# A change to a kernel

A Trainium2 kernel in raw Bass. Each change is traced through the code before it is run; then its result is given, and at the end why.

## The inputs

From the reference program:

~~~python
kernel_name = 'mk_adj_resnorm_d1_adj_r2_423bc6'
~~~

The reference program's inputs, by name, type and shape:

~~~text
x: float32 [16, 512, 384]
adj: float32 [16, 512, 512]
L0_gnn_wq: float32 [384, 384]
L0_gnn_bq: float32 [384]
L0_gnn_wk: float32 [384, 384]
L0_gnn_bk: float32 [384]
L0_gnn_wv: float32 [384, 384]
L0_gnn_bv: float32 [384]
L0_gnn_wo: float32 [384, 384]
L0_gnn_bo: float32 [384]
L0_gnn_w1: float32 [384, 1536]
L0_gnn_b1: float32 [1536]
L0_gnn_w2: float32 [1536, 384]
L0_gnn_b2: float32 [384]
L0_gnn_alpha1: float32 [384]
L0_gnn_gamma1: float32 [384]
L0_gnn_alpha2: float32 [384]
L0_gnn_gamma2: float32 [384]
~~~

## The kernel

This version passes the check below. Parts that the changes do not touch are left out, as marked.

~~~python
from contextlib import ExitStack
import concourse.bass as bass
from concourse import mybir
FP32 = mybir.dt.float32
FP32R = mybir.dt.float32r
ALU = mybir.AluOpType
ACT = mybir.ActivationFunctionType
P = 128
B, N, D = 16, 512, 384
H = 8
DH = D // H
F = 1536
TT = N // P
KT = D // P
JT = F // P
LAST = B - 1
EPS_RMS = 1e-6
EPS_LN = 1e-5
BIG = 3.0e38
DMA = 16
def pieces_of_head(h):
    out, f, end = [], h * DH, (h + 1) * DH
    while f < end:
        t = f // P
        n = min(end, (t + 1) * P) - f
        out.append((t, f - t * P, f - h * DH, n))
        f += n
    return out
def heads_of_tile(t):
    return [h for h in range(H) if any(p[0] == t for p in pieces_of_head(h))]
LO = 64
V_COLS = LO + DH
STACK_DMAS = [2 * len(heads_of_tile(t)) for t in range(KT)]
PAIRS = 2 * H
AHEAD = 3
SIDE = {0: ["k2"], 1: ["v0", "v1"], 2: ["v2", "v3"], 6: ["q0"], 8: ["k0"], 10: ["q1"], 12: ["k1"], 14: ["q2"]}
XT_AT = 3
PROLOGUE_USES = ["q0", "k0", "q1", "k1", "q2"]
PROJECTIONS = [f"{kind}{t}" for t in range(KT) for kind in "qk"]
SHARED_USES = [s for p in range(PAIRS) for s in ([f"pv{(p // 2 - 1) % H}"] if p % 2 else []) + SIDE.get(p, [])]
assert len(SHARED_USES) % 2 == 0
def left_out(step, b):
    if not isinstance(b, int):
        return False
    return b == 0 and step == "pv7" or b == LAST and step in PROLOGUE_USES
def batch_of(step, b):
    if step == "pv7":
        return b - 1
    return b + 1 if step in PROLOGUE_USES else b
def shared_bank(step, prologue=False):
    return (PROLOGUE_USES if prologue else SHARED_USES).index(step) % 2
def use_before(step, b):
    at = SHARED_USES.index(step)
    for s in SHARED_USES[at % 2:at:2][::-1]:
        if not left_out(s, b):
            return s, batch_of(s, b)
    if isinstance(b, int) and b == 0:
        return PROLOGUE_USES[at % 2::2][-1], 0
    s = [s for s in SHARED_USES[at % 2::2] if not left_out(s, b - 1)][-1]
    return s, batch_of(s, b - 1)
def steps_of(p, b, kinds):
    return [(s, s[:-1], int(s[-1])) for s in SIDE.get(p, []) if s[:-1] in kinds and not left_out(s, b)]
def pair_at(b, p):
    return b + p // PAIRS, p % PAIRS // 2, p % 2
def pairs_of(b, p):
    if isinstance(b, int) and not 0 <= b + p // PAIRS < B:
        return []
    return [pair_at(b, p)]
def wait_past(eng, sem, value):
    if isinstance(value, int) and value <= 0:
        return
    eng.wait_ge(sem, value)
def wait_apart(eng, sem, value, passed):
    if isinstance(value, int):
        wait_past(eng, sem, value)
    else:
        eng.compute_val(value)
        eng.wait_ge(passed, 1)
        eng.wait_ge(sem, value)
def attention_phase(nc, xT, adj, wq, bqT, wk, bkT, wv, bv, ctx_dram):
    ctx = ExitStack()
    with ctx:
        def sb(name, shape, dt=FP32):
            return ctx.enter_context(nc.sbuf_tensor(name, shape, dt))
        def pb(name, shape):
            return ctx.enter_context(nc.psum_tensor(name, shape, FP32))
        def sem(name):
            return ctx.enter_context(nc.semaphore(name))
        w_hi = {n: sb(f"w{n}_hi", [P, KT, D], FP32R) for n in "qkv"}
        w_lo = {n: sb(f"w{n}_lo", [P, KT, D], FP32R) for n in "qkv"}
        xT_raw = sb("xT_raw", [P, KT, N])
        xT_hi = sb("xT_hi", [P, KT, N], FP32R)
        xT_lo = sb("xT_lo", [P, KT, N], FP32R)
        stage = {"q": sb("stage_q", [P, 3, N], FP32R), "k": sb("stage_k", [P, 2, N], FP32R)}
        q_both = sb("q_both", [2 * DH, H, 2, N], FP32R)
        k_hl = sb("k_hl", [2 * DH, H, N], FP32R)
        v_s = sb("v_s", [P, TT, H, V_COLS], FP32R)
        adj_s = sb("adj_s", [P, TT, N])
        adj_first = sb("adj_first", [P, 2, N])
        probs = sb("probs", [P, 8, N])
        pT_hi = sb("pT_hi", [P, 2, TT, TT, P], FP32R)
        pT_lo = sb("pT_lo", [P, 2, TT, TT, P], FP32R)
        ctx_stage = sb("ctx_stage", [P, 2, N])
        bq_c = sb("bq_c", [P, KT])
        bk_c = sb("bk_c", [P, KT])
        bv_c = sb("bv_c", [P, H])
        ident = sb("ident", [P, P])
        row_max = sb("row_max", [P, 2 * TT])
        neg_max = sb("neg_max", [P, 2 * TT])
        row_sum = sb("row_sum", [P, 2 * TT])
        inv_sum = sb("inv_sum", [P, 2 * TT])
        ps_s = [pb(f"ps_s{i}", [P, N]) for i in range(2)]
        ps_t = [pb(f"ps_t{i}", [P, 2, N]) for i in range(2)]
        ps_g = [pb(f"ps_g{i}", [P, N]) for i in range(2)]
        w_loaded = {n: sem(f"w{n}_loaded") for n in "qkv"}
        consts_loaded = sem("consts_loaded")
        xT_loaded = sem("xT_loaded")
        adj_loaded = [sem(f"adj_loaded{i}") for i in range(2)]
        adj_first_loaded = sem("adj_first_loaded")
        zeroed = sem("zeroed")
        consts_ready = sem("consts_ready")
        w_step = sem("w_step")
        w_ready = {n: sem(f"w{n}_split") for n in "qkv"}
        xT_hi_done = sem("xT_hi_done")
        xT_split = sem("xT_split")
        proj_ready = sem("proj_ready")
        proj_hi = sem("proj_hi")
        proj_lo = sem("proj_lo")
        stacked = {n: [sem(f"{n}_stacked{t}") for t in range(KT)] for n in "qk"}
        v_ready = sem("v_ready")
        v_hi_done = sem("v_hi_done")
        v_lo_done = sem("v_lo_done")
        scores_ready = sem("scores_ready")
        logits_ready = sem("logits_ready")
        neg_max_ready = sem("neg_max_ready")
        exp_done = sem("exp_done")
        inv_done = sem("inv_done")
        probs_ready = [sem(f"probs_ready{i}") for i in range(2)]
        transposed = sem("transposed")
        pT_hi_done = sem("pT_hi_done")
        pT_lo_done = sem("pT_lo_done")
        pv_ready = sem("pv_ready")
        ctx_staged = sem("ctx_staged")
        ctx_stored = [sem(f"ctx_stored{i}") for i in range(2)]
        bq_scaled = sem("bq_scaled")
        def score_no(b, h, qt):
            return H * TT * b + TT * h + qt + 1
        def ring(h, qt):
            return (TT * h + qt) % 8
        def pair_no(b, h, pair):
            return 2 * H * b + 2 * h + pair + 1
        def proj_at(kind, t):
            return PROJECTIONS.index(f"{kind}{t}")
        def proj_no(b, kind, t):
            return 2 * KT * b + proj_at(kind, t) + 1
        def proj_hi_no(b, kind, t):
            q_before = sum(step[0] == "q" for step in PROJECTIONS[:proj_at(kind, t)])
            return proj_no(b, kind, t) + KT * b + q_before + (kind == "q")
        def context_at(b, p):
            return pairs_of(b, p - 2) if p % 2 else []
        block = ctx.enter_context(nc.Block())
        @block.sync
        def _(sp):
            def load_xT(b):
                sp.dma_start(xT_raw[:, :, :], xT[b].rearrange("(k p) n -> p k n", p=P)).then_inc(xT_loaded, DMA)
            def load_adj(tile, b, pair, loaded):
                rows = adj[b, 2 * pair * P:2 * (pair + 1) * P, :]
                sp.dma_start(tile, rows.rearrange("(t p) k -> p t k", p=P)).then_inc(loaded, DMA)
            def load_adj_pair(b, pair):
                wait_apart(sp, logits_ready, score_no(b - 1, H - 1, 2 * pair + 1), zeroed)
                load_adj(adj_s[:, 2 * pair:2 * pair + 2, :], b, pair, adj_loaded[pair])
            def stack_projection(b, kind, t, earlier):
                if not isinstance(earlier, int) or earlier >= 0:
                    wait_apart(sp, scores_ready, score_no(earlier, heads_of_tile(t)[-1], TT - 1), zeroed)
                sp.wait_ge(proj_lo, proj_no(b, kind, t))
                for h in heads_of_tile(t):
                    for tile, src, dst, n in pieces_of_head(h):
                        if tile != t:
                            continue
                        for part, row in enumerate((dst, DH + dst)):
                            if kind == "q":
                                to = q_both[row:row + n, h, :, :]
                                part_of = stage[kind][src:src + n, part:part + 2, :]
                            else:
                                to, part_of = k_hl[row:row + n, h, :], stage[kind][src:src + n, part, :]
                            sp.dma_start(to.bitcast(FP32), part_of.bitcast(FP32)).then_inc(stacked[kind][t], DMA)
            def store_context(b, h):
                sp.wait_ge(ctx_staged, H * b + h + 1)
                for part, row in enumerate((0, LO)):
                    sp.dma_start(ctx_dram[b, part, h * DH:(h + 1) * DH, :],
                                 ctx_stage[row:row + DH, h % 2, :]).then_inc(ctx_stored[h % 2], DMA)
            def batch(b, last=False):
                for p in range(PAIRS):
                    if p == 0 and not last:
                        sp.wait_ge(xT_split, KT * (b + 1))
                        load_xT(b + 1)
                    if p == 1 and not last:
                        wait_apart(sp, logits_ready, score_no(b, 0, 1), zeroed)
                        load_adj(adj_first[:, :, :], b + 1, 0, adj_first_loaded)
                    if p in (12, 13) and not last:
                        load_adj_pair(b + 1, p - 12)
                    for step, kind, t in steps_of(p - 1, b, "qk"):
                        of = batch_of(step, b)
                        stack_projection(of, kind, t, of - 1)
                    for of, h, _ in context_at(b, p):
                        store_context(of, h)
            wide = probs[:, :, :].rearrange("p a n -> p (a n)")
            for i, (n, w) in enumerate((("q", wq), ("k", wk), ("v", wv))):
                sp.dma_start(wide[:, i * KT * D:(i + 1) * KT * D].rearrange("p (k n) -> p k n", k=KT),
                             w.rearrange("(k p) n -> p k n", p=P)).then_inc(w_loaded[n], DMA)
                if n == "q":
                    load_xT(0)
            sp.wait_ge(zeroed, 1)
            sp.dma_start(bq_c[:, :], bqT).then_inc(consts_loaded, DMA)
            sp.dma_start(bk_c[:, :], bkT).then_inc(consts_loaded, DMA)
            sp.dma_start(bv_c[0:DH, :], bv).then_inc(consts_loaded, DMA)
            load_adj(adj_first[:, :, :], 0, 0, adj_first_loaded)
            load_adj(adj_s[:, 2:4, :], 0, 1, adj_loaded[1])
            load_adj(adj_s[:, 0:2, :], 0, 0, adj_loaded[0])
            for step in PROLOGUE_USES:
                stack_projection(0, step[0], int(step[1]), -1)
            batch(0)
            with sp.Fori(1, LAST) as b:
                batch(b)
            batch(LAST, last=True)
            store_context(LAST, H - 1)
            for par in range(2):
                sp.wait_ge(ctx_stored[par], 2 * DMA * B * H // 2)
        @block.gpsimd
        def _(pool):
            def split_xT(b, k):
                wait_apart(pool, xT_hi_done, b + 1, consts_ready)
                pool.tensor_tensor(xT_lo[:, k, :], xT_raw[:, k, :], xT_hi[:, k, :].bitcast(FP32),
                                   ALU.subtract).then_inc(xT_split, 1)
            def normalise(b, h, pair):
                at = ring(h, 2 * pair + 1)
                wait_apart(pool, inv_done, pair_no(b, h, pair), consts_ready)
                pool.tensor_scalar(probs[:, at, :], probs[:, at, :], inv_sum[:, at:at + 1], None,
                                   ALU.mult).then_inc(probs_ready[1], 1)
            def batch(b, last=False):
                for p in range(PAIRS):
                    for pair in pairs_of(b, p + AHEAD - 1):
                        normalise(*pair)
                    if p == XT_AT and not last:
                        for k in range(KT):
                            split_xT(b + 1, k)
            pool.memset(bv_c[:, :], 0.0).then_inc(zeroed, 1)
            pool.memset(v_s[:, :, :, DH:LO].bitcast(FP32), 0.0).then_inc(consts_ready, 1)
            pool.memset(ident[:, :], 0.0).then_inc(consts_ready, 1)
            pool.wait_ge(consts_ready, 2)
            pool.affine_select(out=ident[:, :], in_=ident[:, :], compare_op=ALU.not_equal, fill=1.0,
                               base=0, pattern=[[-1, P]], channel_multiplier=1).then_inc(consts_ready, 1)
            for k in range(KT):
                split_xT(0, k)
            for p in range(AHEAD - 1):
                normalise(0, p // 2, p % 2)
            batch(0)
            with pool.Fori(1, LAST) as b:
                batch(b)
            batch(LAST, last=True)
        @block.scalar
        def _(act):
            def project_hi(b, kind, t, bank):
                act.wait_ge(proj_ready, proj_no(b, kind, t))
                if t > 0:
                    act.wait_ge(stacked[kind][t - 1], DMA * STACK_DMAS[t - 1] * (b + 1))
                else:
                    wait_past(act, stacked[kind][KT - 1], DMA * STACK_DMAS[KT - 1] * b)
                bias = bq_c if kind == "q" else bk_c
                for part in (0, 2)[:1 + (kind == "q")]:
                    nc.scalar.activation(stage[kind][:, part, :], ps_g[bank][:, :], ACT.Identity,
                                         bias=bias[:, t:t + 1]).then_inc(proj_hi, 1)
            def xT_high(b):
                act.wait_ge(xT_loaded, DMA * (b + 1))
                wait_past(act, v_ready, TT * b)
                nc.scalar.activation(xT_hi[:, :, :], xT_raw[:, :, :], ACT.Copy).then_inc(xT_hi_done, 1)
            def v_hi(b, kt):
                act.wait_ge(v_ready, TT * b + kt + 1)
                wait_past(act, pv_ready, H * b)
                nc.scalar.activation(v_s[:, kt, :, 0:DH],
                                     ps_g[shared_bank(f"v{kt}")][:, 0:D].rearrange("p (h d) -> p h d", h=H),
                                     ACT.Copy)\
                  .then_inc(v_hi_done, 1)
            def exponent(b, h, qt):
                at = ring(h, qt)
                act.wait_ge(neg_max_ready, pair_no(b, h, qt // 2))
                nc.scalar.activation(probs[:, at, :], probs[:, at, :], ACT.Exp,
                                     bias=neg_max[:, at:at + 1], accum_out=row_sum[:, at:at + 1])\
                  .then_inc(exp_done, 1)
            def pT_high(b, h, pair):
                act.wait_ge(transposed, pair_no(b, h, pair))
                wait_past(act, pv_ready, H * b + h - 1)
                nc.scalar.activation(pT_hi[:, h % 2, 2 * pair:2 * pair + 2, :, :],
                                     ps_t[pair][:, :, :].rearrange("p q (k i) -> p q k i", k=TT), ACT.Copy)\
                  .then_inc(pT_hi_done, 1)
            def stage_context(b, h):
                act.wait_ge(pv_ready, H * b + h + 1)
                wait_past(act, ctx_stored[h % 2], 2 * DMA * (H // 2 * b + h // 2))
                bank = shared_bank(f"pv{h}")
                nc.scalar.activation(ctx_stage[0:V_COLS, h % 2, :], ps_g[bank][0:V_COLS, :], ACT.Identity,
                                     bias=bv_c[0:V_COLS, h:h + 1]).then_inc(ctx_staged, 1)
            def batch(b, last=False):
                for p in range(PAIRS):
                    for of, h, pair in pairs_of(b, p - 1):
                        pT_high(of, h, pair)
                    for of, h, pair in pairs_of(b, p + AHEAD):
                        exponent(of, h, 2 * pair)
                        exponent(of, h, 2 * pair + 1)
                    for of, h, _ in context_at(b, p):
                        stage_context(of, h)
                    for step, kind, t in steps_of(p, b, ("v", "q", "k")):
                        if kind == "v":
                            v_hi(b, t)
                        else:
                            project_hi(batch_of(step, b), kind, t, shared_bank(step))
                    if p == XT_AT and not last:
                        xT_high(b + 1)
            xT_high(0)
            act.wait_ge(consts_loaded, 3 * DMA)
            act.wait_ge(consts_ready, 3)
            act.wait_ge(bq_scaled, 1)
            for step in PROLOGUE_USES:
                project_hi(0, step[0], int(step[1]), shared_bank(step, prologue=True))
            for p in range(AHEAD):
                for qt in range(2 * (p % 2), 2 * (p % 2) + 2):
                    exponent(0, p // 2, qt)
            batch(0)
            with act.Fori(1, LAST) as b:
                batch(b)
            batch(LAST, last=True)
            pT_high(LAST, H - 1, 1)
            stage_context(LAST, H - 1)
        @block.vector
        def _(dve):
            def project_lo(b, kind, t, bank):
                dve.wait_ge(proj_hi, proj_hi_no(b, kind, t))
                bias = bq_c if kind == "q" else bk_c
                nc.vector.scalar_tensor_tensor(out=stage[kind][:, 1, :], in0=ps_g[bank][:, :],
                                               scalar=bias[:, t:t + 1], in1=stage[kind][:, 0, :].bitcast(FP32),
                                               op0=ALU.add, op1=ALU.subtract).then_inc(proj_lo, 1)
            def v_lo(b, kt):
                dve.wait_ge(v_hi_done, TT * b + kt + 1)
                nc.vector.tensor_tensor(v_s[:, kt, :, LO:V_COLS],
                                        ps_g[shared_bank(f"v{kt}")][:, 0:D].rearrange("p (h d) -> p h d", h=H),
                                        v_s[:, kt, :, 0:DH].bitcast(FP32), ALU.subtract).then_inc(v_lo_done, 1)
            def logits(b, h, pair):
                for qt in (2 * pair, 2 * pair + 1):
                    at = ring(h, qt)
                    rows = adj_first[:, qt, :] if h == 0 and pair == 0 else adj_s[:, qt, :]
                    wait_apart(dve, scores_ready, score_no(b, h, qt), consts_loaded)
                    if h == 0 and pair == 0:
                        wait_apart(dve, adj_first_loaded, DMA * (b + 1), consts_loaded)
                    elif h == 0 or h == 1 and pair == 0:
                        wait_apart(dve, adj_loaded[pair], DMA * (b + 1), consts_loaded)
                    wait_apart(dve, transposed, pair_no(b, h, pair) - 4, consts_loaded)
                    nc.vector.tensor_tensor_reduce(out=probs[:, at, :], in0=ps_s[qt % 2][:, :],
                                                   in1=rows, scale=1.0, scalar=-BIG,
                                                   op0=ALU.add, op1=ALU.max,
                                                   accum_out=row_max[:, at:at + 1]).then_inc(logits_ready, 1)
            def negate_max(b, h, pair):
                at = ring(h, 2 * pair)
                dve.wait_ge(logits_ready, score_no(b, h, 2 * pair + 1))
                nc.vector.tensor_scalar(neg_max[:, at:at + 2], row_max[:, at:at + 2], -1.0, None, ALU.mult)\
                    .then_inc(neg_max_ready, 1)
            def invert_sum(b, h, pair):
                at = ring(h, 2 * pair)
                dve.wait_ge(exp_done, score_no(b, h, 2 * pair + 1))
                nc.vector.reciprocal(inv_sum[:, at:at + 2], row_sum[:, at:at + 2]).then_inc(inv_done, 1)
            def normalise(b, h, pair):
                at = ring(h, 2 * pair)
                dve.wait_ge(inv_done, pair_no(b, h, pair))
                nc.vector.tensor_scalar(probs[:, at, :], probs[:, at, :], inv_sum[:, at:at + 1], None,
                                        ALU.mult).then_inc(probs_ready[0], 1)
            def pT_low(b, h, pair):
                dve.wait_ge(pT_hi_done, pair_no(b, h, pair))
                s = slice(2 * pair, 2 * pair + 2)
                nc.vector.tensor_tensor(pT_lo[:, h % 2, s, :, :].rearrange("p q k i -> p (q k i)"),
                                        ps_t[pair][:, :, :].rearrange("p q n -> p (q n)"),
                                        pT_hi[:, h % 2, s, :, :].rearrange("p q k i -> p (q k i)").bitcast(FP32),
                                        ALU.subtract).then_inc(pT_lo_done, 1)
            def batch(b, last=False):
                for p in range(PAIRS):
                    for ahead in pairs_of(b, p + AHEAD):
                        logits(*ahead)
                    for pair in pairs_of(b, p + AHEAD - 1):
                        invert_sum(*pair)
                    for ahead in pairs_of(b, p + AHEAD):
                        negate_max(*ahead)
                    for pair in pairs_of(b, p - 1):
                        pT_low(*pair)
                    for pair in pairs_of(b, p + AHEAD - 1):
                        normalise(*pair)
                    for step, kind, t in steps_of(p, b, ("v", "q", "k")):
                        if kind == "v":
                            v_lo(b, t)
                        else:
                            project_lo(batch_of(step, b), kind, t, shared_bank(step))
            wide = probs[:, :, :].rearrange("p a n -> p (a n)")
            steps = 0
            for i, n in enumerate("qkv"):
                w_raw = wide[:, i * KT * D:(i + 1) * KT * D]
                dve.wait_ge(w_loaded[n], DMA)
                if n == "q":
                    nc.vector.tensor_scalar(w_raw, w_raw, DH ** -0.5, None, ALU.mult).then_inc(w_step, 1)
                    steps += 1
                    dve.wait_ge(w_step, steps)
                hi, lo = (w[n][:, :, :].rearrange("p k n -> p (k n)") for w in (w_hi, w_lo))
                nc.vector.tensor_copy(hi, w_raw).then_inc(w_step, 1)
                steps += 1
                dve.wait_ge(w_step, steps)
                nc.vector.tensor_tensor(lo, w_raw, hi.bitcast(FP32), ALU.subtract).then_inc(w_ready[n], 1)
                if n == "q":
                    dve.wait_ge(consts_loaded, 3 * DMA)
                    nc.vector.tensor_scalar(bq_c[:, :], bq_c[:, :], DH ** -0.5, None, ALU.mult)\
                        .then_inc(bq_scaled, 1)
            dve.wait_ge(bq_scaled, 1)
            dve.wait_ge(w_ready["v"], 1)
            for step in PROLOGUE_USES:
                project_lo(0, step[0], int(step[1]), shared_bank(step, prologue=True))
            for p in range(AHEAD):
                logits(0, p // 2, p % 2)
                negate_max(0, p // 2, p % 2)
            for p in range(AHEAD - 1):
                invert_sum(0, p // 2, p % 2)
                normalise(0, p // 2, p % 2)
            batch(0)
            with dve.Fori(1, LAST) as b:
                batch(b)
            batch(LAST, last=True)
            pT_low(LAST, H - 1, 1)
        @block.tensor
        def _(pe):
            def wait_for_bank(step, b):
                user, of = use_before(step, b)
                kind, no = user[:-1], int(user[-1])
                if kind == "v":
                    pe.wait_ge(v_lo_done, TT * of + no + 1)
                elif kind == "pv":
                    pe.wait_ge(ctx_staged, H * of + no + 1)
                else:
                    pe.wait_ge(proj_lo, proj_no(of, kind, no))
            def three_passes(out, pairs, done):
                n = 0
                for (a_hi, a_lo), (b_hi, b_lo) in pairs:
                    for lhsT, rhs in ((a_hi, b_hi), (a_hi, b_lo), (a_lo, b_hi)):
                        last = nc.tensor.matmul(out, lhsT=lhsT, rhs=rhs, start=(n == 0),
                                                stop=(n == 3 * len(pairs) - 1))
                        n += 1
                last.then_inc(done, 1)
            def project(b, kind, t, bank):
                cols = slice(t * P, (t + 1) * P)
                three_passes(ps_g[bank][:, :],
                             [((w_hi[kind][:, k, cols], w_lo[kind][:, k, cols]),
                               (xT_hi[:, k, :], xT_lo[:, k, :])) for k in range(KT)], proj_ready)
            def project_v(b, kt):
                toks = slice(kt * P, (kt + 1) * P)
                three_passes(ps_g[shared_bank(f"v{kt}")][:, 0:D],
                             [((xT_hi[:, k, toks], xT_lo[:, k, toks]),
                               (w_hi["v"][:, k, :], w_lo["v"][:, k, :])) for k in range(KT)], v_ready)
            def scores(b, h, qt):
                if qt == 0:
                    for t, *_ in pieces_of_head(h):
                        pe.wait_ge(stacked["q"][t], DMA * STACK_DMAS[t] * (b + 1))
                        pe.wait_ge(stacked["k"][t], DMA * STACK_DMAS[t] * (b + 1))
                wait_past(pe, logits_ready, score_no(b, h, qt) - 2)
                toks = slice(qt * P, (qt + 1) * P)
                nc.tensor.matmul(ps_s[qt % 2][:, :], lhsT=q_both[:, h, 0, toks], rhs=k_hl[:, h, :],
                                 start=True, stop=False)
                nc.tensor.matmul(ps_s[qt % 2][:, :], lhsT=q_both[:, h, 1, toks], rhs=k_hl[:, h, :],
                                 start=False, stop=True).then_inc(scores_ready, 1)
            def transpose_probs(b, h, pair):
                for i in range(2):
                    pe.wait_ge(probs_ready[i], pair_no(b, h, pair))
                wait_past(pe, pT_lo_done, pair_no(b, h, pair) - 2)
                for j in range(2):
                    for kt in range(TT):
                        last = nc.tensor.transpose(ps_t[pair][:, j, kt * P:(kt + 1) * P],
                                                   probs[:, ring(h, 2 * pair + j), kt * P:(kt + 1) * P],
                                                   ident[:, :])
                last.then_inc(transposed, 1)
            def attend(b, h):
                if h == 0:
                    pe.wait_ge(v_lo_done, TT * b + TT)
                pe.wait_ge(pT_lo_done, pair_no(b, h, 1))
                out = ps_g[shared_bank(f"pv{h}")][0:V_COLS, :]
                for kt in range(TT):
                    v_head = v_s[:, kt, h, :]
                    for part, pT in enumerate((pT_hi[:, h % 2], pT_lo[:, h % 2])):
                        last = nc.tensor.matmul(out, lhsT=v_head, rhs=pT[:, :, kt, :],
                                                start=(kt == 0 and part == 0), stop=(kt == TT - 1 and part == 1))
                last.then_inc(pv_ready, 1)
            def batch(b, last=False):
                for p in range(PAIRS):
                    for of, h, pair in pairs_of(b, p + AHEAD):
                        scores(of, h, 2 * pair)
                        scores(of, h, 2 * pair + 1)
                    transpose_probs(b, p // 2, p % 2)
                    for of, h, _ in context_at(b, p):
                        wait_for_bank(f"pv{h}", b)
                        attend(of, h)
                    for step, kind, t in steps_of(p, b, ("v", "q", "k")):
                        wait_for_bank(step, b)
                        if kind == "v":
                            project_v(b, t)
                        else:
                            of = batch_of(step, b)
                            if t == 0 and kind == "q":
                                pe.wait_ge(xT_split, KT * (of + 1))
                            project(of, kind, t, shared_bank(step))
            pe.wait_ge(consts_ready, 3)
            pe.wait_ge(xT_split, KT)
            for i, step in enumerate(PROLOGUE_USES):
                pe.wait_ge(w_ready[step[0]], 1)
                if i >= 2:
                    pe.wait_ge(proj_lo, i - 1)
                project(0, step[0], int(step[1]), shared_bank(step, prologue=True))
            for p in range(AHEAD):
                for qt in range(2 * (p % 2), 2 * (p % 2) + 2):
                    scores(0, p // 2, qt)
            pe.wait_ge(w_ready["v"], 1)
            batch(0)
            with pe.Fori(1, LAST) as b:
                batch(b)
            batch(LAST, last=True)
            wait_for_bank("pv7", B)
            attend(LAST, H - 1)
def feed_forward_phase(nc, x, ctx_dram, wo, bo, w1, b1T, w2, b2, alpha1, gamma1, alpha2, gamma2, out):
    ctx = ExitStack()
    with ctx:
        def sb(name, shape, dt=FP32):
            return ctx.enter_context(nc.sbuf_tensor(name, shape, dt))
        def pb(name, shape):
            return ctx.enter_context(nc.psum_tensor(name, shape, FP32))
        def sem(name):
            return ctx.enter_context(nc.semaphore(name))
        BUFS = 3
        wo_hi = sb("wo_hi", [P, KT, D], FP32R)
        wo_lo = sb("wo_lo", [P, KT, D], FP32R)
        w1_hi = sb("w1_hi", [P, KT, F], FP32R)
        w1_lo = sb("w1_lo", [P, KT, F], FP32R)
        w2_hi = sb("w2_hi", [P, JT, D], FP32R)
        w2_lo = sb("w2_lo", [P, JT, D], FP32R)
        ctx_a = sb("ctx_a", [P, KT, N])
        ctx_b = sb("ctx_b", [P, KT, N])
        ctx_hi = sb("ctx_hi", [P, KT, N], FP32R)
        ctx_lo = sb("ctx_lo", [P, KT, N], FP32R)
        x1 = sb("x1", [P, TT, D])
        x1T_hi = sb("x1T_hi", [P, KT, N], FP32R)
        x1T_lo = sb("x1T_lo", [P, KT, N], FP32R)
        hidden = sb("hidden", [P, BUFS, N])
        h_hi = sb("h_hi", [P, JT, N], FP32R)
        h_lo = sb("h_lo", [P, JT, N], FP32R)
        y = sb("y", [P, TT, D])
        z = sb("z", [P, TT, D])
        squares = [sb(f"squares{i}", [P, D], mybir.dt.bfloat16) for i in range(2)]
        b1_c = sb("b1_c", [P, JT])
        bo_b = sb("bo_b", [P, D])
        b2_b = sb("b2_b", [P, D])
        alpha1_b = sb("alpha1_b", [P, D])
        gamma1_b = sb("gamma1_b", [P, D])
        alpha2_b = sb("alpha2_b", [P, D])
        gamma2_b = sb("gamma2_b", [P, D])
        ident = sb("ident2", [P, P])
        minus_half = sb("minus_half", [P, TT])
        sum_sq = [sb(f"sum_sq{i}", [P, TT]) for i in range(2)]
        mean_sq = [sb(f"mean_sq{i}", [P, TT]) for i in range(2)]
        rms = [sb(f"rms{i}", [P, TT]) for i in range(2)]
        stats = sb("stats", [P, TT, 6])
        mean_var = sb("mean_var", [P, TT, 2])
        var_eps = sb("var_eps", [P, TT])
        inv_std = sb("inv_std", [P, TT])
        ps_h = [pb(f"ps_h{i}", [P, N]) for i in range(BUFS)]
        ps_x = [pb(f"ps_x{i}", [P, N]) for i in range(KT)]
        ps_y = [pb(f"ps_y{i}", [P, N]) for i in range(2)]
        chunk_loaded = [sem(f"chunk_loaded{i}") for i in range(7)]
        chunk_hi = sem("chunk_hi")
        chunk_lo = sem("chunk_lo")
        consts_loaded = sem("consts2_loaded")
        consts_ready = sem("consts2_ready")
        ctx_loaded = sem("ctx_loaded")
        ctx_summed = sem("ctx_summed")
        ctx_hi_done = sem("ctx_hi_done")
        ctx_split = sem("ctx_split")
        x1_rows_loaded = sem("x1_rows_loaded")
        xbo_ready = sem("xbo_ready")
# ... lines 586 to 615 left out
        def flat(a):
            return a.rearrange("p a b -> p (a b)")
        JC = JT // 3
        CHUNKS = [(flat(hidden[:, :, :])[:, 0:KT * D], wo.rearrange("(k p) d -> p k d", p=P),
# ... lines 620 to 625 left out
        CHUNK_BEFORE = {3: 0, 4: 1, 5: 2, 6: 4}
        CHUNK_AT = {2: 4, 5: 5, 8: 6}
        CTX_AT = {3: 0, 4: 1, 5: 2}
        WO_AT = {8: 0, 9: 1, 10: 2, 11: 3}
        block = ctx.enter_context(nc.Block())
        @block.sync
        def _(sp):
            def rows(ap):
                return ap.rearrange("(t p) d -> p t d", p=P)
            def load_chunk(i):
                if i in CHUNK_BEFORE:
                    sp.wait_ge(chunk_lo, CHUNK_BEFORE[i] + 1)
                buf, src, _, _ = CHUNKS[i]
                if len(src.shape) == 3:
                    buf = buf.rearrange("p (a b) -> p a b", b=src.shape[2])
                sp.dma_start(buf, src).then_inc(chunk_loaded[i], DMA)
            def load_context(b):
                for part, buf in enumerate((ctx_a, ctx_b)):
                    sp.dma_start(buf[:, :, :], ctx_dram[b, part].rearrange("(k p) n -> p k n", p=P))\
                      .then_inc(ctx_loaded, DMA)
            def load_x1_rows(b):
                sp.dma_start(x1[:, :, :], rows(x[b])).then_inc(x1_rows_loaded, DMA)
            def store(b, t):
                sp.wait_ge(out_ready, TT * b + t + 1)
                sp.dma_start(out[b, t * P:(t + 1) * P, :], z[:, t, :]).then_inc(out_stored, DMA)
            def batch(b, first=False, last=False):
                if not last:
                    sp.wait_ge(ctx_split, KT * (b + 1))
                    load_context(b + 1)
                if first:
                    for i in (4, 5, 6):
                        load_chunk(i)
                    sp.wait_ge(chunk_lo, 6)
                else:
                    for t in (TT - 2, TT - 1):
                        store(b - 1, t)
                    wait_apart(sp, out_stored, DMA * TT * b, consts_loaded)
                sp.dma_start(z[:, :, :], rows(x[b])).then_inc(z_rows_loaded, DMA)
                if not last:
                    wait_apart(sp, xb2_ready, TT * (b + 1), consts_loaded)
                    wait_apart(sp, x1_transposed, KT * (b + 1), consts_loaded)
                    load_x1_rows(b + 1)
                for t in (0, 1):
                    store(b, t)
            load_chunk(0)
            load_context(0)
            load_x1_rows(0)
            load_chunk(1)
            for i, (tile, vector) in enumerate(((bo_b, bo), (alpha1_b, alpha1), (gamma1_b, gamma1))):
                sp.dma_start(tile[:, :], vector.partition_broadcast(P)).then_inc(consts_loaded, DMA)
            load_chunk(2)
            load_chunk(3)
            sp.dma_start(b1_c[:, :], b1T).then_inc(consts_loaded, DMA)
            for tile, vector in ((b2_b, b2), (alpha2_b, alpha2), (gamma2_b, gamma2)):
                sp.dma_start(tile[:, :], vector.partition_broadcast(P)).then_inc(consts_loaded, DMA)
            batch(0, first=True)
            with sp.Fori(1, LAST) as b:
                batch(b)
            batch(LAST, last=True)
            for t in (TT - 2, TT - 1):
                store(LAST, t)
            sp.wait_ge(out_stored, DMA * TT * B)
        @block.gpsimd
        def _(pool):
            def power(n, b, t, squared, mean_ready, done):
                wait_apart(pool, squared, TT * b + t + 1, consts_ready)
                pool.tensor_scalar(mean_sq[n][:, t:t + 1], sum_sq[n][:, t:t + 1], 1.0 / D, EPS_RMS,
                                   ALU.mult, ALU.add).then_inc(mean_ready, 1)
                pool.wait_ge(mean_ready, TT * b + t + 1)
                pool.tensor_tensor(rms[n][:, t:t + 1], mean_sq[n][:, t:t + 1], minus_half[:, t:t + 1], ALU.pow)\
                    .then_inc(done, 1)
            def inverse_std(b, t):
                wait_apart(pool, aggregated, TT * b + t + 1, consts_ready)
                pool.tensor_scalar(var_eps[:, t:t + 1], mean_var[:, t, 1:2], EPS_LN, None, ALU.add)\
                    .then_inc(var_ready, 1)
                pool.wait_ge(var_ready, TT * b + t + 1)
                pool.tensor_tensor(inv_std[:, t:t + 1], var_eps[:, t:t + 1], minus_half[:, t:t + 1], ALU.pow)\
                    .then_inc(inv_std_ready, 1)
            def sum_context(b):
                pool.wait_ge(ctx_loaded, 2 * DMA * (b + 1))
                for k in range(KT):
                    pool.tensor_tensor(ctx_a[:, k, :], ctx_a[:, k, :], ctx_b[:, k, :], ALU.add)\
                        .then_inc(ctx_summed, 1)
            def add_bo(b):
                pool.wait_ge(x1_rows_loaded, DMA * (b + 1))
                for t in range(TT):
                    pool.tensor_tensor(x1[:, t, :], x1[:, t, :], bo_b[:, :], ALU.add).then_inc(xbo_ready, 1)
            def first_norm(b):
                def add_gamma(t):
                    pool.wait_ge(scaled1, TT * b + t + 1)
                    pool.tensor_tensor(x1[:, t, :], x1[:, t, :], gamma1_b[:, :], ALU.add).then_inc(x1_ready, 1)
                for t in range(TT):
                    power(0, b, t, squared1, mean1_ready, rms1_ready)
                    if t > 0:
                        add_gamma(t - 1)
                add_gamma(TT - 1)
            def batch(b, first=False, last=False):
# ... lines 723 to 726 left out
                if first:
                    pool.wait_ge(chunk_lo, 7)
                else:
                    pool.wait_ge(summed, TT * b)
                for t in range(TT):
# ... lines 732 to 757 left out
        @block.scalar
        def _(act):
            def split_chunk(i):
                act.wait_ge(chunk_loaded[i], DMA)
                nc.scalar.activation(CHUNKS[i][2], CHUNKS[i][0], ACT.Copy).then_inc(chunk_hi, 1)
            def context_high(b, k):
                act.wait_ge(ctx_summed, KT * b + k + 1)
                wait_past(act, wo_ready, TT * b)
                nc.scalar.activation(ctx_hi[:, k, :], ctx_a[:, k, :], ACT.Copy).then_inc(ctx_hi_done, 1)
            def square(n, b, t, rows, ready, squared):
                act.wait_ge(ready, TT * b + t + 1)
                wait_past(act, squared, TT * b + t)
                nc.scalar.activation(squares[n][:, :], rows[:, t, :], ACT.Square,
                                     accum_out=sum_sq[n][:, t:t + 1]).then_inc(squared, 1)
            def x1T_high(b, k):
                act.wait_ge(x1_transposed, KT * b + k + 1)
                wait_past(act, up_ready, JT * b)
                nc.scalar.activation(x1T_hi[:, k, :], ps_x[k][:, :], ACT.Copy).then_inc(x1T_hi_done, 1)
            def batch(b, first=False, last=False):
                for j in range(JT):
                    act.wait_ge(up_ready, JT * b + j + 1)
                    wait_past(act, h_lo_done, JT * b + j + 1 - BUFS)
                    nc.scalar.activation(hidden[:, j % BUFS, :], ps_h[j % BUFS][:, :], ACT.Silu,
                                         bias=b1_c[:, j:j + 1]).then_inc(hidden_ready, 1)
                    if first and j in CHUNK_AT:
                        split_chunk(CHUNK_AT[j])
                    if not last and j in CTX_AT:
                        context_high(b + 1, CTX_AT[j])
                    if not last and j - 1 in WO_AT:
                        square(0, b + 1, WO_AT[j - 1], x1, resid1_ready, squared1)
                if not last:
                    square(0, b + 1, TT - 1, x1, resid1_ready, squared1)
                for t in range(TT):
                    square(1, b, t, y, resid2_ready, squared2)
                    if t == 1 and not last:
                        for k in range(KT):
                            x1T_high(b + 1, k)
            split_chunk(0)
            for k in range(KT):
                context_high(0, k)
            split_chunk(1)
            for t in range(TT):
                square(0, 0, t, x1, resid1_ready, squared1)
            split_chunk(2)
            split_chunk(3)
            for k in range(KT):
                x1T_high(0, k)
            act.wait_ge(consts_loaded, 7 * DMA)
            act.wait_ge(chunk_lo, 4)
            batch(0, first=True)
            with act.Fori(1, LAST) as b:
                batch(b)
            batch(LAST, last=True)
        @block.vector
        def _(dve):
            def split_chunk(i):
                buf, _, hi, lo = CHUNKS[i]
                dve.wait_ge(chunk_hi, i + 1)
                nc.vector.tensor_tensor(lo, buf, hi.bitcast(FP32), ALU.subtract).then_inc(chunk_lo, 1)
            def context_low(b, k):
                dve.wait_ge(ctx_hi_done, KT * b + k + 1)
                nc.vector.tensor_tensor(ctx_lo[:, k, :], ctx_a[:, k, :], ctx_hi[:, k, :].bitcast(FP32),
                                        ALU.subtract).then_inc(ctx_split, 1)
            def first_residual(b, t):
                dve.wait_ge(wo_ready, TT * b + t + 1)
                dve.wait_ge(xbo_ready, TT * b + t + 1)
                nc.vector.tensor_tensor(x1[:, t, :], ps_x[t % 2][:, 0:D], x1[:, t, :], ALU.add)\
                    .then_inc(resid1_ready, 1)
            def first_scale(b, t):
                dve.wait_ge(rms1_ready, TT * b + t + 1)
                nc.vector.scalar_tensor_tensor(out=x1[:, t, :], in0=x1[:, t, :], scalar=rms[0][:, t:t + 1],
                                               in1=alpha1_b[:, :], op0=ALU.mult, op1=ALU.mult)\
                    .then_inc(scaled1, 1)
            def x1T_low(b, k):
                dve.wait_ge(x1T_hi_done, KT * b + k + 1)
                nc.vector.tensor_tensor(x1T_lo[:, k, :], ps_x[k][:, :], x1T_hi[:, k, :].bitcast(FP32),
                                        ALU.subtract).then_inc(x1T_lo_done, 1)
            def second_residual(b, t):
                dve.wait_ge(down_ready, TT * b + t + 1)
                dve.wait_ge(xb2_ready, TT * b + t + 1)
                nc.vector.tensor_tensor(y[:, t, :], ps_y[t % 2][:, 0:D], y[:, t, :], ALU.add)\
                    .then_inc(resid2_ready, 1)
            def second_norm(b, t):
                dve.wait_ge(rms2_ready, TT * b + t + 1)
                nc.vector.scalar_tensor_tensor(out=y[:, t, :], in0=y[:, t, :], scalar=rms[1][:, t:t + 1],
                                               in1=alpha2_b[:, :], op0=ALU.mult, op1=ALU.mult)\
                    .then_inc(scaled2, 1)
                dve.wait_ge(xg_ready, TT * b + t + 1)
                dve.wait_ge(scaled2, TT * b + t + 1)
                nc.vector.tensor_tensor(z[:, t, :], y[:, t, :], z[:, t, :], ALU.add).then_inc(summed, 1)
                dve.wait_ge(summed, TT * b + t + 1)
                nc.vector.bn_stats(stats[:, t, :], z[:, t, :]).then_inc(stats_done, 1)
                wait_apart(dve, stats_done, TT * b + t + 1, consts_loaded)
                nc.vector.bn_aggr(mean_var[:, t, :], stats[:, t, :]).then_inc(aggregated, 1)
            def finish(b, t):
                dve.wait_ge(inv_std_ready, TT * b + t + 1)
                nc.vector.tensor_scalar(z[:, t, :], z[:, t, :], mean_var[:, t, 0:1], inv_std[:, t:t + 1],
                                        ALU.subtract, ALU.mult).then_inc(out_ready, 1)
# ... lines 856 to 912 left out
        def _(pe):
            def three_passes(out_ps, pairs, done):
                n = 0
                for (a_hi, a_lo), (b_hi, b_lo) in pairs:
                    for lhsT, rhs in ((a_hi, b_hi), (a_hi, b_lo), (a_lo, b_hi)):
                        last = nc.tensor.matmul(out_ps, lhsT=lhsT, rhs=rhs, start=(n == 0),
                                                stop=(n == 3 * len(pairs) - 1))
                        n += 1
                last.then_inc(done, 1)
            def project_out(b, t):
                if t < 2:
                    wait_past(pe, x1T_lo_done, KT * b)
                else:
                    pe.wait_ge(resid1_ready, TT * b + t - 1)
                toks = slice(t * P, (t + 1) * P)
                three_passes(ps_x[t % 2][:, 0:D],
                             [((ctx_hi[:, k, toks], ctx_lo[:, k, toks]), (wo_hi[:, k, :], wo_lo[:, k, :]))
                              for k in range(KT)], wo_ready)
            def transpose_x1(b):
                pe.wait_ge(x1_ready, TT * (b + 1))
                pe.wait_ge(resid1_ready, TT * (b + 1))
                for k in range(KT):
                    for t in range(TT):
                        last = nc.tensor.transpose(ps_x[k][:, t * P:(t + 1) * P], x1[:, t, k * P:(k + 1) * P],
                                                   ident[:, :])
                    last.then_inc(x1_transposed, 1)
# ... lines 939 to 978 left out
def transformer_layer(nc, x, xT, adj, wq, bqT, wk, bkT, wv, bv, wo, bo, w1, b1T, w2, b2,
                      alpha1, gamma1, alpha2, gamma2, out):
    ctx_dram = nc.dram_tensor("ctx_dram", (B, 2, D, N), FP32, kind="Internal").ap()
    attention_phase(nc, xT, adj, wq, bqT, wk, bkT, wv, bv, ctx_dram)
    feed_forward_phase(nc, x, ctx_dram, wo, bo, w1, b1T, w2, b2, alpha1, gamma1, alpha2, gamma2, out)
def kernel(x, adj, **layer):
# ... lines 985 to 989 left out
    def per_partition(v, tiles):
        return v.reshape(tiles, -1).T
# ... lines 992 to 1000 left out
    for name, a in ins:
        arrays[f"in_{name}"] = _np.ascontiguousarray(a)
        args.append(nc.dram_tensor(f"in_{name}", a.shape, mybir.dt.from_np(a.dtype), kind="ExternalInput").ap())
    args.append(nc.dram_tensor("out_0", (B, N, D), FP32, kind="ExternalOutput").ap())
# ... lines 1005 to 1008 left out
~~~

## The check

Each version is built for the chip and then run in the instruction-level simulator with its race detector on. The run must end, and the outputs must be finite and agree with the reference within bounds. A version can fail by a data race, a semaphore race, a deadlock, NaN or inf, wrong values, a read of memory that it has not written, or a refusal by the build. The simulator fills memory that was never written with NaN and refuses most reads of bytes that still belong to an earlier tile.

## Change 1, to the kernel above

~~~diff
--- before.py
+++ after.py
@@ -36,6 +36,7 @@
 SIDE = {0: ["k2"], 1: ["v0", "v1"], 2: ["v2", "v3"], 6: ["q0"], 8: ["k0"], 10: ["q1"], 12: ["k1"], 14: ["q2"]}
 XT_AT = 3
 PROLOGUE_USES = ["q0", "k0", "q1", "k1", "q2"]
+PARTS_HI = {"q": (0, 2), "k": (0,)}
 PROJECTIONS = [f"{kind}{t}" for t in range(KT) for kind in "qk"]
 SHARED_USES = [s for p in range(PAIRS) for s in ([f"pv{(p // 2 - 1) % H}"] if p % 2 else []) + SIDE.get(p, [])]
 assert len(SHARED_USES) % 2 == 0
@@ -153,9 +154,8 @@
             return PROJECTIONS.index(f"{kind}{t}")
         def proj_no(b, kind, t):
             return 2 * KT * b + proj_at(kind, t) + 1
-        def proj_hi_no(b, kind, t):
-            q_before = sum(step[0] == "q" for step in PROJECTIONS[:proj_at(kind, t)])
-            return proj_no(b, kind, t) + KT * b + q_before + (kind == "q")
+        def proj_hi_no(b, kind, t, parts):
+            return 3 * KT * b + sum(len(PARTS_HI[s[0]]) for s in PROJECTIONS[:proj_at(kind, t)]) + parts
         def context_at(b, p):
             return pairs_of(b, p - 2) if p % 2 else []
         block = ctx.enter_context(nc.Block())
@@ -172,7 +172,8 @@
             def stack_projection(b, kind, t, earlier):
                 if not isinstance(earlier, int) or earlier >= 0:
                     wait_apart(sp, scores_ready, score_no(earlier, heads_of_tile(t)[-1], TT - 1), zeroed)
-                sp.wait_ge(proj_lo, proj_no(b, kind, t))
+                wait_apart(sp, proj_lo, proj_no(b, kind, t), zeroed)
+                sp.wait_ge(proj_hi, proj_hi_no(b, kind, t, len(PARTS_HI[kind])))
                 for h in heads_of_tile(t):
                     for tile, src, dst, n in pieces_of_head(h):
                         if tile != t:
@@ -267,7 +268,7 @@
                 else:
                     wait_past(act, stacked[kind][KT - 1], DMA * STACK_DMAS[KT - 1] * b)
                 bias = bq_c if kind == "q" else bk_c
-                for part in (0, 2)[:1 + (kind == "q")]:
+                for part in PARTS_HI[kind]:
                     nc.scalar.activation(stage[kind][:, part, :], ps_g[bank][:, :], ACT.Identity,
                                          bias=bias[:, t:t + 1]).then_inc(proj_hi, 1)
             def xT_high(b):
@@ -333,7 +334,7 @@
         @block.vector
         def _(dve):
             def project_lo(b, kind, t, bank):
-                dve.wait_ge(proj_hi, proj_hi_no(b, kind, t))
+                dve.wait_ge(proj_hi, proj_hi_no(b, kind, t, 1))
                 bias = bq_c if kind == "q" else bk_c
                 nc.vector.scalar_tensor_tensor(out=stage[kind][:, 1, :], in0=ps_g[bank][:, :],
                                                scalar=bias[:, t:t + 1], in1=stage[kind][:, 0, :].bitcast(FP32),
@@ -386,15 +387,15 @@
                         invert_sum(*pair)
                     for ahead in pairs_of(b, p + AHEAD):
                         negate_max(*ahead)
+                    for step, kind, t in steps_of(p - 1, b, ("v", "q", "k")):
+                        if kind == "v":
+                            v_lo(b, t)
+                        else:
+                            project_lo(batch_of(step, b), kind, t, shared_bank(step))
                     for pair in pairs_of(b, p - 1):
                         pT_low(*pair)
                     for pair in pairs_of(b, p + AHEAD - 1):
                         normalise(*pair)
-                    for step, kind, t in steps_of(p, b, ("v", "q", "k")):
-                        if kind == "v":
-                            v_lo(b, t)
-                        else:
-                            project_lo(batch_of(step, b), kind, t, shared_bank(step))
             wide = probs[:, :, :].rearrange("p a n -> p (a n)")
             steps = 0
             for i, n in enumerate("qkv"):
@@ -439,6 +440,8 @@
                     pe.wait_ge(ctx_staged, H * of + no + 1)
                 else:
                     pe.wait_ge(proj_lo, proj_no(of, kind, no))
+                    if kind == "q":
+                        pe.wait_ge(proj_hi, proj_hi_no(of, kind, no, 2))
             def three_passes(out, pairs, done):
                 n = 0
                 for (a_hi, a_lo), (b_hi, b_lo) in pairs:
@@ -512,7 +515,9 @@
             for i, step in enumerate(PROLOGUE_USES):
                 pe.wait_ge(w_ready[step[0]], 1)
                 if i >= 2:
+                    user = PROLOGUE_USES[i - 2]
                     pe.wait_ge(proj_lo, i - 1)
+                    pe.wait_ge(proj_hi, proj_hi_no(0, user[0], int(user[1]), len(PARTS_HI[user[0]])))
                 project(0, step[0], int(step[1]), shared_bank(step, prologue=True))
             for p in range(AHEAD):
                 for qt in range(2 * (p % 2), 2 * (p % 2) + 2):
~~~

### Trace

1. The hunks, in order.
 - `PARTS_HI` names the ScalarE parts of a projection: q has 0 and 2, k has 0.
 - `proj_hi_no` gains `parts` and a new formula over semaphore `proj_hi`.
 - `stack_projection` (sync) waits for `proj_lo` through `wait_apart`, then for `proj_hi`.
 - `project_hi` loops over `PARTS_HI[kind]`, reading `ps_g[bank]` and writing `stage`.
 - `project_lo` (VectorE) waits for `proj_hi_no(b, kind, t, 1)`.
 - In the VectorE `batch`, `v_lo` and `project_lo` use `steps_of(p - 1, ...)` and go before `pT_low` and `normalise`.
 - `wait_for_bank` (TensorE) adds a `proj_hi` wait for q users.
 - The TensorE prologue adds a `proj_hi` wait for i >= 2.

2. Do the new counts match the increments? `PROJECTIONS` is q0, k0, q1, k1, q2, k2, with part counts 2, 1, 2, 1, 2, 1, a sum of 9 = 3 * KT. In batch 0 ScalarE reaches 2, 3, 5, 6, 8 in the prologue and 9 with k2 at p = 0. `proj_hi_no(0, q, 0, 1)` is 1, (k,0,1) is 3, (q,1,1) is 4, (q,2,1) is 7. Full counts are 2, 3, 5, 6, 8, 9. For b = 1, q0 is 10 and 11; for b = 15, k2 is 144. The old q0 count was 1 + 0 + 0 + 1 = 2, so the old wait covered both parts and the new one covers only part 0. Only ScalarE increments `proj_hi`, in queue order, so each value has one meaning.

3. Does the shifted loop skip a step? `SIDE` keys run from 0 to 14, so p - 1 runs over 0..14 at p = 1..15; p = 0 asks for key -1 and gets an empty list. `left_out` still drops q0, k0, q1, k1, q2 for b = 15, while k2 and v0..v3 are kept. Nothing is lost at a batch edge.

4. Can the delay close a cycle? `SHARED_USES` has 18 entries: k2, pv7, v0, v1, v2, v3, pv0, pv1, q0, pv2, k0, pv3, q1, pv4, k1, pv5, q2, pv6.
 - TensorE p = 1: scores for pair 4, transpose of pair 1, pv7, then v0 waits for k2's lo. VectorE p = 1 reaches it after `logits` of pair 4 (scores already issued), `invert_sum` of pair 3 (exp at ScalarE p = 0) and `negate_max` of pair 4. Its `proj_hi` comes from ScalarE at p = 0.
 - p = 2: v2 and v3 wait for v0's and v1's lo. VectorE p = 2 needs scores of pair 5, which TensorE issues before v2. ScalarE's `v_hi` of v0, v1 belongs to p = 1.
 - p = 3: `attend` of head 0 needs four `v_lo_done`; VectorE p = 3 supplies v2 and v3 after `logits` of pair 6, whose scores precede the attend.
 - Transpose at p needs `pT_lo` of pair p - 2, done at VectorE p - 1. The lo steps ahead of it belong to p - 2, already projected. Normalised rows for pair p come from VectorE and GpSimd p - 2.
 These orders progress.

5. The late steps and the batch boundary. q2's lo happens at p = 15; sync `stack_projection` for q2 is also at p = 15, and next-batch k2 at p = 0 waits on q2 with `proj_lo` and the full `proj_hi`. Scores of the next batch's head 0 start at p = 13 and need q0 and k0, whose lo steps are at p = 7 and 9. Head 2 needs q1 and k1 at the next batch's p = 1; their lo steps are at p = 11 and 13. Head 5 is scored at p = 7, after k2's lo at p = 1. Sync loads the next `adj_s` second half at p = 13 before stacking k1, and VectorE needs it at p = 14. No wait turns back.

6. Are the stage buffers safe? `stage["q"]` parts 0 and 2 come from ScalarE, part 1 from VectorE. `project_lo` reads part 0 and its wait covers it. ScalarE waited for the previous tile's `stacked` before part 0, so the part 1 write follows those DMAs. The DMA of `part:part + 2` reads 0..1 and 1..2; sync now waits for both `proj_lo` and the full `proj_hi`. Part 2 is therefore closed.

7. Is a bank overwritten by TensorE before ScalarE's second read? In the prologue, q1 waits for `proj_lo` 1 and `proj_hi` 2, k1 for 2 and 3, q2 for 3 and 5. Batch 0's k2 finds q2 through `use_before` and waits for 8. k0 after q0 and k1 after q1 take the added line too. TensorE against the readers is ordered.

8. Are the two readers of one bank ordered against each other? For q0 in the prologue, ScalarE issues
 `nc.scalar.activation(stage[kind][:, part, :], ps_g[bank][:, :], ...)` for part 0 (`proj_hi` = 1) and again for part 2 (`proj_hi` = 2), both reading all of `ps_g[0]`, 128 partitions x 512 fp32. VectorE wakes at `proj_hi` >= 1 and its `scalar_tensor_tensor` reads `in0=ps_g[bank][:, :]`, the same bank and all four quadrants. ScalarE's part 2 has no wait on `proj_lo`, and VectorE has none on the value 2. Nothing orders them in either direction.
 In the prologue both are due at once. For q0, q1, q2 in the loop the later placement on VectorE only makes overlap less likely; no semaphore replaces it.

9. Does a read against a read matter? The Trainium skill's PSUM page says two engines on one bank x quadrant at once raise `PSUM_COLLISION`, reads against reads included, ScalarE with VectorE measured, and colliding readers mostly get wrong data. The old count of 2 made these reads disjoint in time. k has one part, so its wait of 1 is complete; `v_lo` and `pT_low` also wait for their only ScalarE read.

10. Remaining places. `v_lo` before `pT_low` writes `v_s` after `v_hi`, which waits for `pv_ready` H * b, so the previous batch's attends are over. The extra TensorE and sync waits use ordinary semaphore values. No operand or space changes. The unprinted feed-forward lines are untouched.

11. Weighing. Counts, progress, stage buffers and bank reuse hold. The one open pair is ScalarE's part 2 read against VectorE's `project_lo` read of the same `ps_g` bank, first met at q0 in the prologue. The bytes are only read, so a detector limited to conflicts with writes could let it through; by the chip's bank rule it is a conflict that nothing orders. The forecast is a PSUM bank conflict, with real doubt on whether read against read is reported.

Verdict before the run: it fails with a data race (chance of passing: 38 in 100).

### Result

The version failed with a data race.

~~~text
PsumBankConflict: PSUM bank conflict (core 0): DVE READ(ps_g0) and the earlier Activation READ(ps_g0) both use PSUM bank 6, partitions 0-31, and nothing orders them: the earlier instruction is Activation instruction #3 and engine DVE is only synchronized with Activation instructions through #2.
Prior Instruction I-693 : ACT Activation out=[dt.float32r@stage_q_set+1024:[[1536, 128], [1, 512]]] in=[dt.float32@ps_g0_set:[[512, 128], [1, 512]], dt.float32@bq_c_set:[[3, 128], [1, 1]], 1, 0] func=ActivationFunctionType.Identity  update:S[proj_hi]++1
Current Instruction I-1348 : DVE TensorScalarPtr wait:S[proj_hi]>=1 out=[dt.float32r@stage_q_set+512:[[1536, 128], [1, 512]]] in=[dt.float32@ps_g0_set:[[512, 128], [1, 512]], dt.float32@bq_c_set:[[3, 128], [1, 1]], dt.float32@stage_q_set:[[1536, 128], [1, 512]]] op0=AluOpType.add reverse0=False op1=AluOpType.subtract reverse1=False apply_transpose=False is_tensor_scalar_addr=False is_scalar_tensor_tensor=True is_tensor_tensor_scan=False negate_second_output=False  update:S[proj_lo]++1
~~~

## Trying a fix

Step 8 found this fault. Activation #3 is q0's part 2 read of `ps_g0`, incrementing `proj_hi` to 2. The DVE read waits for `proj_hi` >= 1, so its knowledge ends at Activation #2, part 0. Copying part 2 from staged part 0 keeps the early wake.

~~~diff
--- before.py
+++ after.py
@@ -269,7 +269,10 @@
                     wait_past(act, stacked[kind][KT - 1], DMA * STACK_DMAS[KT - 1] * b)
                 bias = bq_c if kind == "q" else bk_c
-                for part in PARTS_HI[kind]:
-                    nc.scalar.activation(stage[kind][:, part, :], ps_g[bank][:, :], ACT.Identity,
-                                         bias=bias[:, t:t + 1]).then_inc(proj_hi, 1)
+                nc.scalar.activation(stage[kind][:, 0, :], ps_g[bank][:, :], ACT.Identity,
+                                     bias=bias[:, t:t + 1]).then_inc(proj_hi, 1)
+                for part in PARTS_HI[kind][1:]:
+                    wait_apart(act, proj_hi, proj_hi_no(b, kind, t, 1), consts_ready)
+                    nc.scalar.activation(stage[kind][:, part, :], stage[kind][:, 0, :].bitcast(FP32),
+                                         ACT.Copy).then_inc(proj_hi, 1)
             def xT_high(b):
                 act.wait_ge(xT_loaded, DMA * (b + 1))
~~~

ScalarE now reads each projection bank once, and VectorE waits for that read. Part 2 copies the already rounded part 0, so its value stays the same; the two engines share only SBUF reads. The new ScalarE wait orders the copy after its own part 0 write, and counts remain 2 for q and 1 for k. The remaining risks are the computed wait inside the loop and a fault hidden in the shifted VectorE order. Passing is likely. Chance of passing: 84 in 100.

The patched version passed the check.

The run confirms that the patched version passes; it was not run on a chip. The patch cures the fault: ScalarE reads each projection's bank once, before VectorE can, and the early wake and later placement stay. What it adds is one wait for each q tile: part 2 waits for part 0's completion. TensorE's two added `proj_hi` waits are more order than bank reuse now needs, since `proj_lo` already follows the only ScalarE read.

## Why change 1 failed

The rule is that two engines' accesses to one PSUM bank and quadrant must be ordered, reads against reads included. The run applied it, and the Trainium skill's PSUM page states it. Before the change, the old `proj_hi_no` gave the full count for a q tile, so VectorE started after both ScalarE reads. On a chip, overlapping ScalarE and VectorE reads were measured to raise `PSUM_COLLISION` and mostly return wrong data.

The trace in hindsight. Step 8 decided it, with the exact pair, the bank tensor and the wait for `proj_hi` >= 1; step 9 supplied the rule. Step 11 doubted whether read against read is reported; the run settles that it is.

The claim in step 8 that q tiles inside the loop have the same open pair follows from the code, but the failing run stopped at the prologue. The patched version mends both places, since they share `project_hi`. Step 7's added waits were right while part 2 read the bank; with the copy they are no longer needed there.

To carry over. When a wait is lowered from the last to an earlier one of several increments by another engine, list what the later instructions still read or write; if they touch a PSUM bank and quadrant that the waiting engine touches, and nothing else orders them, the pair is a conflict, even with no write in it.
